# A change to a kernel

A Trainium2 kernel in raw Bass. Each change is traced through the code before it is run; then its result is given, and at the end why.

## The inputs

From the reference program:

~~~python
kernel_name = 'mk_flamingo_gated_d1_seqx_r2_ab2b24'
~~~

The reference program's inputs, by name, type and shape:

~~~text
x: float32 [4, 1024, 512]
ctx_1024: float32 [4, 1024, 512]
mask_BxS2_ik0: int32 [4, 1024]
g_xattn: float32 [1]
g_ffn: float32 [1]
L0_xattn_Wq: float32 [512, 512]
L0_xattn_bq: float32 [512]
L0_xattn_Wk: float32 [512, 512]
L0_xattn_bk: float32 [512]
L0_xattn_Wv: float32 [512, 512]
L0_xattn_bv: float32 [512]
L0_xattn_Wo: float32 [512, 512]
L0_xattn_bo: float32 [512]
L0_ffn_W1: float32 [2048, 512]
L0_ffn_b1: float32 [2048]
L0_ffn_W2: float32 [512, 2048]
L0_ffn_b2: float32 [512]
~~~

## The kernel

This version passes the check below. Parts that the changes do not touch are left out, as marked.

~~~python
from contextlib import ExitStack
import concourse.bass as bass
from concourse import mybir
F32 = mybir.dt.float32
F16 = mybir.dt.float16
BF16 = mybir.dt.bfloat16
I32 = mybir.dt.int32
ALU = mybir.AluOpType
ACT = mybir.ActivationFunctionType
AX = mybir.AxisListType
RMAX = bass.bass_isa.ReduceOp.max
P = 128
B, S, D, H, DK, F = 4, 1024, 512, 16, 32, 2048
TOK = B * S
# ... lines 15 to 17 left out
GH = P // DK
GROUPS = B * H // GH
KT = S // P
KEPT = 16
IN_SPACE, IN_RING = 3, 11
# ... lines 23 to 31 left out
def hold(eng, semaphore, value, passed):
    eng.wait_ge(semaphore, value)
    eng.sem_inc(passed, 1)
# ... lines 35 to 39 left out
def stage_project(nc, d, k):
    with ExitStack() as ctx:
        sb = lambda n, s, t: ctx.enter_context(nc.sbuf_tensor(n, s, t))
        sem = lambda n: ctx.enter_context(nc.semaphore(n))
# ... lines 44 to 68 left out
        RING = 6
        pj = [ctx.enter_context(nc.psum_tensor(f"proj{i}", [P, HALF], F32)) for i in range(RING)]
# ... lines 71 to 76 left out
        projected, evacuated = sem("projected"), sem("evacuated")
# ... lines 78 to 147 left out
        def _(pool):
            pool.sem_inc(cl_ready, 2)
            pool.sem_inc(ch_ready, 1)
# ... lines 151 to 157 left out
            for i, g in enumerate((d["g_xattn"], d["g_ffn"])):
# ... lines 159 to 169 left out
            pool.sem_inc(consts_done, 1)
# ... lines 171 to 182 left out
            pool.sem_inc(fill_done, 1)
            pool.wait_ge(rows_in, 16 * len(rows))
            pool.wait_ge(cl_ready, 3)
            def parts(b, s):
                n = 2 * b + s
                pool.wait_ge(c_loaded[s], 16 * (b + 1))
                hold(pool, projected, OUT * n + 8, pool_passed)
# ... lines 190 to 196 left out
            for g in range(GROUPS // B):
                of = d["key_rows"].rearrange("(b g) r s -> g b r s", b=B)[g]
                row = lambda i, n: key_rows[:, i].rearrange("b (o s) -> b o s", o=1).to_broadcast([B, n, S])
# ... lines 200 to 207 left out
        def _(pe):
            pe.sem_inc(projected, 2 * OUT)
            pe.sem_inc(turned, 2 * DC)
            def product(n, j, lh, ll, rh, rl):
                pe.wait_ge(evacuated, OUT * n + j + 1 + OUT - RING)
                for c in range(DC):
                    for part, (a, w) in enumerate(((lh, rh), (lh, rl), (ll, rh))):
                        last = nc.tensor.matmul(pj[j % RING][:], a(c), w(c), start=(c == 0 and part == 0),
                                                stop=(c == DC - 1 and part == 2))
                last.then_inc(projected, 1)
# ... lines 218 to 224 left out
            with pe.Fori(0, B) as b:
                for s in range(2):
                    n = 2 * b + s
                    pe.wait_ge(cl_ready, n + 3)
                    for e in range(4):
                        sl = slice(e * P, e * P + P)
                        product(n, e, lambda c: k.wh[:, 0, c, sl], lambda c: k.wl[:, 0, c, sl],
                                lambda c: ch[:, s, c], lambda c: cl[:, s, c])
                    pe.wait_ge(lo_done, 2)
                    for t in range(4):
                        sl = slice(t * P, t * P + P)
                        product(n, 4 + t, lambda c: ch[:, s, c, sl], lambda c: cl[:, s, c, sl],
# ... lines 237 to 244 left out
                    for e in range(4):
                        sl = slice(e * P, e * P + P)
                        product(n, 8 + e, lambda c: k.wh[:, 2, c, sl], lambda c: k.wl[:, 2, c, sl],
                                lambda c: xh[:, c], lambda c: xl[:, c])
        @block.scalar
        def _(act):
            act.sem_inc(evacuated, OUT)
            for s in range(2):
                act.sem_inc(stored[s], 16 * STORES)
# ... lines 254 to 261 left out
            def chunk(b, s, last, head=False):
                n = 2 * b + s
                for e in range(4):
                    if head and e == 3:
                        deviation(0)
                    act.wait_ge(projected, OUT * (n + 2) + e + 1)
                    act.wait_ge(km_ready, 4 * n + e + 1)
                    nc.scalar.activation(kf[:, e], pj[e % RING][:], ACT.Identity, scale=1 / W_UP,
                                         bias=k.bk[:, e:e + 1]).then_inc(evacuated, 1)
                def high(c):
                    act.wait_ge(turned, DC * (n + 2) + c + 1)
                    if c == 0:
                        act.wait_ge(projected, OUT * (n + 1) + OUT)
                    nc.scalar.copy(xh[:, c], tp[c % 2][:]).then_inc(xh_ready, 1)
                for t in range(4):
                    act.wait_ge(projected, OUT * (n + 2) + 5 + t)
# ... lines 278 to 281 left out
                    nc.scalar.activation(vf[:, s, t], pj[(4 + t) % RING][:], ACT.Copy, scale=1 / W_UP).then_inc(evacuated, 1)
# ... lines 283 to 299 left out
                for e in range(4):
                    act.wait_ge(projected, OUT * (n + 2) + 9 + e)
                    act.wait_ge(q_lo, 4 * n + e + 1)
                    nc.scalar.activation(qf[:, e], pj[(8 + e) % RING][:], ACT.Identity, scale=1 / W_UP,
# ... lines 304 to 319 left out
        def _(dve):
            dve.sem_inc(xn_ready, 8)
            dve.sem_inc(w_topped, 2)
            dve.sem_inc(keep_ready, 2)
            dve.sem_inc(xl_ready, DC)
            dve.sem_inc(km_ready, 4)
            dve.sem_inc(k_lo, 4)
            dve.sem_inc(rstd_ready, 1)
            dve.sem_inc(q_lo, 4)
# ... lines 329 to 415 left out
def load_stacks(sp, d, k, q, ks, t, loaded):
    part = lambda name: d[name].rearrange("t (h p) s -> t p h s", p=DK)[t]
    for i, name in enumerate(("QH", "QH", "QL")):
        sp.dma_start(q[i * DK:(i + 1) * DK], part(name)).then_inc(loaded, 16)
    for i, name in enumerate(("KH", "KL", "KH")):
        sp.dma_start(ks[i * DK:(i + 1) * DK], part(name)).then_inc(loaded, 16)
# ... lines 422 to 424 left out
def stage_attend(nc, d, k):
    with ExitStack() as ctx:
        out = OutputBuffers(nc, ctx, k)
        sb = lambda n, s, t: ctx.enter_context(nc.sbuf_tensor(n, s, t))
        sem = lambda n: ctx.enter_context(nc.semaphore(n))
        KP = KT // 2
        STEPS = 2 * KP
        SU = STEPS * GH
        MU = GH * S // P
        RING = 3
        NB = 3
# ... lines 436 to 439 left out
        v = [sb(f"v{i}", [P, KT, P], F32) for i in range(NB)]
# ... lines 441 to 443 left out
        xt = sb("max_rows", [P, S], F16)
# ... lines 445 to 451 left out
        ring = [ctx.enter_context(nc.psum_tensor(f"ring{i}", [P, 2, HALF], F32)) for i in range(RING)]
        oacc = ctx.enter_context(nc.psum_tensor("o_acc", [P, HALF], F32))
        dacc = ctx.enter_context(nc.psum_tensor("sum_acc", [P, HALF], F32))
        banks = [r[:, j] for r in ring for j in range(2)] + [oacc[:], dacc[:]]
        loaded = [sem(f"group_loaded{i}") for i in range(NB)]
        rows_landed = [sem(f"max_rows_landed{i}") for i in range(2)]
        x_loaded = [sem(f"x_ahead_loaded{i}") for i in range(2)]
        scores_done, exp_done, pair_done = sem("scores_done"), sem("exp_done"), sem("pair_summed")
        max_scored, max_done = sem("max_scored"), sem("max_done")
        e_ready, x_turned, xt_copied = sem("minus_max_ready"), sem("minus_max_turned"), sem("max_rows_copied")
        pv_done, o_summed, o_taken, sums_taken = sem("pv_done"), sem("o_summed"), sem("o_taken"), sem("sums_taken")
# ... lines 463 to 471 left out
        def units(step):
            count, out = {"S": 0, "M": 0, "V": 0}, []
            for kind in STEP:
                i = count[kind]
                count[kind] += 1
                if kind == "S":
                    out.append(("S", GH * step + i))
# ... lines 479 to 488 left out
        FULL = [u for s in range(STEPS) for u in units(s)]
        RINGED = [u for u in FULL if u[0] != "V"]
        PREPARE = [("M", i) for i in range(MU // 2)] + [("X", 0)] + [("M", i) for i in range(MU // 2, AHEAD)]
        FROM = -len(PREPARE) % RING
        assert len(RINGED) % RING == 0 and OWN <= GH * TURN_OWN and OWN + MU // 2 <= GH * TURN_NEXT
# ... lines 494 to 497 left out
        def steps(eng, body):
            for t in range(GROUPS):
                body(t, t // NB, t % NB, t == 0, t < GROUPS - 1)
        @block.sync
        def _(sp):
            def load(t, buf):
                if t >= 2:
                    sp.wait_ge(scores_done, SU * t)
                if t == 0:
                    sp.sem_inc(loaded[0], 16 * STACK_LOADS)
                else:
                    load_stacks(sp, d, k, qs[buf], ks[buf], t, loaded[buf])
                if t >= 2:
                    sp.wait_ge(pv_done, STEPS * (t - 1) + 2)
# ... lines 512 to 517 left out
            def body(t, u, buf, first, prepare):
                if t + 2 < GROUPS:
                    load(t + 2, (buf + 2) % NB)
# ... lines 521 to 523 left out
                if prepare:
                    max_rows(t + 1, (buf + 1) % NB, 0)
                else:
                    for s in range(2):
                        sp.wait_ge(o_stored[s], 32 * (GROUPS // B + 1))
# ... lines 529 to 543 left out
            store(GROUPS - 1, 1)
            out.sync(nc, sp, d, k, o_stored)
        @block.tensor
        def _(pe):
            def after(kind, i, t):
                if kind == "S":
                    pe.wait_ge(exp_done, SU * (t + 1) + i + 1)
# ... lines 551 to 558 left out
            def maximum(slot, i, buf):
                h, q = head_and_tile(i)
                for j in range(2):
                    for c in range(0, P, DK):
                        last = nc.tensor.matmul(ring[slot][c:c + DK, j], qs[buf][:, h, q * P + c:q * P + c + DK],
                                                ks[buf][:, h, j * HALF:(j + 1) * HALF], tile_position=(0, c), start=True, stop=True)
                last.then_inc(max_scored, 1)
            def turn(slot, x, t):
                pe.wait_ge(e_ready, 2 * t + x + 1)
                for j in range(4):
                    for c in range(0, P, DK):
                        last = nc.tensor.matmul(ring[slot][c:c + DK, 0, j * P:(j + 1) * P], k.extra[:, 4 * x + j, c:c + DK], k.id16[:],
                                                tile_position=(0, c), start=True, stop=True)
                last.then_inc(x_turned, 1)
            def product(s, part, t, buf):
                hf, kp = divmod(s, KP)
                if part < 2:
                    kt = 2 * kp + part
                    if part == 0:
                        pe.wait_ge(exp_done, SU * (t + 1) + GH * (s + 1))
                        if kp == 0:
                            pe.wait_ge(o_taken, 2 * t + hf)
                    for h in range(GH):
                        last = nc.tensor.matmul(oacc[h * DK:(h + 1) * DK], v[buf][:, kt, h * DK:(h + 1) * DK], prob[:, s % 2, h, part],
                                                tile_position=(0, h * DK), start=(kt == 0), stop=(kt == KT - 1))
                    if kt == KT - 1:
                        last.then_inc(o_summed, 1)
                else:
                    pe.wait_ge(pair_done, SU * t + GH * (s + 1))
                    if kp == 0:
                        pe.wait_ge(sums_taken, 2 * t + hf)
                    for h in range(GH):
                        last = nc.tensor.matmul(dacc[h * DK:(h + 1) * DK], k.ones[:], pair[:, s % 2, h],
                                                tile_position=(0, h * DK), start=(kp == 0), stop=(kp == KP - 1))
                    last.then_inc(pv_done, 1)
            def body(t, u, buf, first, prepare):
                at = 0
                seen = [(kind, i, t - 1) for kind, i in (PREPARE if first else RINGED)[-RING:]]
                for kind, i in FULL:
                    if kind == "V":
                        s, part = i
                        if s >= 0:
                            product(s, part, t, buf)
                        elif not first:
                            product(STEPS - 1, part, t - 1, (buf - 1) % NB)
                        continue
                    if kind in "MX" and not prepare:
                        continue
                    after(*seen[-RING])
                    slot = at % RING
                    seen.append((kind, i, t))
                    at += 1
                    if kind == "S":
                        s, h = divmod(i, GH)
                        hf, kp = divmod(s, KP)
                        if kp == 0 and h == 0:
                            pe.wait_ge(rows_landed[hf], 16 * GH * (t + 2))
                        for j in range(2):
                            kt = 2 * kp + j
                            for c in range(0, P, DK):
                                last = nc.tensor.matmul(ring[slot][c:c + DK, j], ks[buf][:, h, kt * P + c:kt * P + c + DK],
                                                        qs[buf][:, h, hf * HALF:(hf + 1) * HALF], tile_position=(0, c), start=True, stop=True)
                        last.then_inc(scores_done, 1)
                    elif kind == "M":
                        if i == 0:
                            pe.wait_ge(loaded[(buf + 1) % NB], 16 * LOADS * (u + 1 + (buf + 1) // NB))
                        maximum(slot, i, (buf + 1) % NB)
                    elif kind == "N":
                        maximum(slot, i, buf)
                    else:
                        turn(slot, i, t + (kind == "X"))
            pe.sem_inc(pv_done, STEPS + 2)
            pe.sem_inc(scores_done, 2 * SU)
            pe.wait_ge(k.group0_loaded, 16 * STACK_LOADS)
            for n, (kind, i) in enumerate(PREPARE):
                if n >= RING:
                    before, j = PREPARE[n - RING]
                    pe.wait_ge(max_done if before == "M" else xt_copied, j + 1)
                if kind == "M":
                    maximum((n + FROM) % RING, i, 0)
                else:
# ... lines 640 to 649 stand in the diff
                for i in range(SU):
                    s, h = divmod(i, GH)
                    pool.wait_ge(exp_done, SU * (t + 1) + i + 1)
                    nc.gpsimd.tensor_tensor(pair[:, s % 2, h], prob[:, s % 2, h, 0], prob[:, s % 2, h, 1], ALU.add).then_inc(pair_done, 1)
            out.weight_maximum(nc, pool)
            for i in range(2):
                pool.wait_ge(x_loaded[i], 16)
                add_output_bias(nc, k, i)
            steps(pool, body)
            out.gpsimd(nc, pool, k)
        @block.scalar
        def _(act):
            def copy_rows(slot, x, t):
                act.wait_ge(rows_landed[x], 16 * GH * (t + 1))
                act.wait_ge(x_turned, 2 * (t + 1) + x + 1)
                nc.scalar.copy(xt[:, x * HALF:(x + 1) * HALF], ring[slot][:, 0]).then_inc(xt_copied, 1)
            def minus_max(half, t):
                act.wait_ge(max_done, MU * t + (half + 1) * MU // 2)
                act.wait_ge(x_turned, 2 * t + half + 1)
                tiles = slice(half * KT // 2, (half + 1) * KT // 2)
                ex = k.extra[:].rearrange("p q (h r) -> p h r q", r=XR)
                nc.scalar.activation(ex[:, :, 0, tiles], mraw[:, half * MU // 2:(half + 1) * MU // 2].rearrange("p (h q) -> p h q", h=GH),
                                     ACT.Copy, scale=-1 / MAX_ROW).then_inc(e_ready, 1)
            def take_out(hf, t):
                n = 2 * t + hf
                act.wait_ge(on_ready, n + 1)
                act.wait_ge(o_summed, n + 1)
                nc.scalar.copy(osum[:], oacc[:]).then_inc(o_taken, 1)
            def high(hf, t):
                n = 2 * t + hf
                bias = k.bv[:, t:t + 1]
                act.wait_ge(on_ready, n + 2)
                act.wait_ge(o_stored[hf], 32 * (t + 1))
                nc.scalar.activation(oh[:, hf], on[:], ACT.Identity, bias=bias).then_inc(oh_ready, 1)
            def body(t, u, buf, first, prepare):
                at = 0
                for kind, i in FULL:
                    if kind == "V" or (kind in "MX" and not prepare):
                        continue
                    slot = at % RING
                    at += 1
                    if kind == "S":
                        s, h = divmod(i, GH)
                        if h == 0:
                            act.wait_ge(pv_done, STEPS * (t + 1) + s + 1)
                        if t == 2 and s < 2 and h == 1:
                            out.load_w(act, d, 0, s)
                        act.wait_ge(scores_done, SU * (t + 2) + i + 1)
                        nc.scalar.activation(prob[:, s % 2, h], ring[slot][:], ACT.Exp, scale=SM_SCALE).then_inc(exp_done, 1)
                        if (s, h) == (TURN_OWN - 1, 3):
                            minus_max(1, t)
                        if (s, h) == (TURN_NEXT - 1, 3) and prepare:
                            minus_max(0, t + 1)
                        if (s, h) == (KP, 3):
                            take_out(0, t)
                        if (s, h) == (0, 3) and not first:
                            take_out(1, t - 1)
                        if (s, h) == (KP + 3, 0):
                            high(0, t)
                        if (s, h) == (3, 0) and not first:
                            high(1, t - 1)
                    elif kind in "XY":
                        copy_rows(slot, i, t + (kind == "X"))
            act.sem_inc(exp_done, SU)
            for x in range(2):
                act.sem_inc(rows_landed[x], 16 * GH)
            for n, (kind, i) in enumerate(PREPARE):
                if kind == "X":
                    minus_max(i, 0)
                    copy_rows((n + FROM) % RING, i, 0)
            steps(act, body)
            take_out(1, GROUPS - 1)
            high(1, GROUPS - 1)
            out.scalar(nc, act, d, k)
        @block.vector
        def _(dve):
            def maximum(slot, i, t):
                half, at = divmod(i, MU // 2)
                dve.wait_ge(max_scored, MU * t + i + 1)
                if at == 0 and t > 0:
                    dve.wait_ge(e_ready, 2 * t + half - 1)
                nc.vector.tensor_reduce(mraw[:, i:i + 1], ring[slot][:], AX.XY, ALU.max).then_inc(max_done, 1)
            def sums_out(hf, t):
                n = 2 * t + hf
                dve.wait_ge(pv_done, STEPS + 2 + STEPS * t + (hf + 1) * KP)
                nc.vector.transpose(sums[:].rearrange("p b j -> p (b j)"), dacc[:]).then_inc(sums_taken, 1)
            def invert(hf, t):
                n = 2 * t + hf
                dve.wait_ge(sums_taken, n + 1)
# ... lines 739 to 744 left out
            def normalize(hf, t):
                n = 2 * t + hf
                dve.wait_ge(rec_ready, n + 1)
                dve.wait_ge(o_taken, n + 1)
                dve.wait_ge(oh_ready, n)
                nc.vector.tensor_tensor(on[:], osum[:], rec[:], ALU.mult).then_inc(on_ready, 1)
            def low(part, hf, t):
                cols = slice(part * HALF // 2, (part + 1) * HALF // 2)
# ... lines 753 to 760 left out
            def body(t, u, buf, first, prepare):
                at = 0
                if t == 2:
                    out.weight_scales(nc, dve, k)
                for s in range(STEPS):
                    m = 0
                    for kind, i in units(s):
                        if kind == "V":
                            continue
                        if kind in "MX" and not prepare:
                            m += kind == "M"
                        else:
                            slot = at % RING
                            at += 1
                            if kind == "N":
                                maximum(slot, i, t)
                            elif kind == "M":
                                maximum(slot, i, t + 1)
                            m += kind in "MN"
                        if kind in "MN" and (s % KP, m - 1) in AFTER:
                            piece = AFTER[s % KP, m - 1]
                            if s >= KP:
                                piece(0, t)
                            elif not first:
                                piece(1, t - 1)
            nc.vector.tensor_reduce(out.w_max[:], k.w_top[:], AX.X, ALU.max).then_inc(out.w_max_ready, 1)
            dve.sem_inc(out.x2_ready, 8)
            dve.sem_inc(x_turned, 2)
            dve.sem_inc(on_ready, 1)
            for hf in range(2):
                dve.sem_inc(o_stored[hf], 32)
            for n, (kind, i) in enumerate(PREPARE):
                if kind == "M":
                    maximum((n + FROM) % RING, i, 0)
            steps(dve, body)
            for piece in (sums_out, invert, spread, normalize, low_first, low_second):
                piece(1, GROUPS - 1)
            out.vector(nc, dve, k, banks)
def load_x(eng, d, k, b, s, loaded):
    eng.dma_start(k.xb[s], d["x"][b].rearrange("(h t p) e -> h p t e", h=2, p=P)[s]).then_inc(loaded, 16)
def add_output_bias(nc, k, s):
    return nc.gpsimd.tensor_tensor(k.xb[s], k.xb[s], k.bo[:].rearrange("p (o e) -> p o e", o=1).to_broadcast([P, 4, D]), ALU.add)
class OutputBuffers:
    def __init__(self, nc, ctx, k):
        sb = lambda n, s, t: ctx.enter_context(nc.sbuf_tensor(n, s, t))
        sem = lambda n: ctx.enter_context(nc.semaphore(n))
        TILES = TOK // P
        self.oh, self.ol = k.wh[:, 0:GH // 2], k.wl[:, 0:GH // 2]
        self.w = sb("ffn_w_in", [P, 2, F], F32)
        self.w_max, self.w_all, self.w_inv = sb("w_max", [P, 2], F32), sb("w_max_all", [P, 2], F32), sb("w_inverse", [P, 2], F32)
        self.stats = sb("ln2_stats", [P, 4, 6], F32)
        self.mv = sb("ln2_mean_var", [P, TILES, 2], F32)
        self.ext = sb("x2_row_extrema", [P, 2, TILES], F32)
        self.std = sb("ln2_std", [P, TILES], F32)
        self.spare = sb("table_spare", [P, 1], F32)
        self.o_in, self.x_loaded, self.w_loaded = ([sem(f"{n}{i}") for i in range(2)] for n in ("o_loaded", "x_again_loaded", "ffn_w_loaded"))
        self.xb_ready, self.projected, self.x2_ready, self.x2_topped = sem("x_bias_ready"), sem("out_projected"), sem("x2_ready"), sem("x2_topped")
        self.stats_done, self.aggr_done, self.std_ready = sem("stats2_done"), sem("aggr2_done"), sem("std2_ready")
        self.w_max_ready, self.w_all_ready, self.w_step = sem("w_max_ready"), sem("w_max_all_ready"), sem("w_scale_step")
        self.w_inv_ready, self.w_clipped, self.w_rounded, self.w_done = sem("w_inverse_ready"), sem("w_clipped"), sem("w_rounded"), sem("w_integers_ready")
        self.end_step = sem("ln2_step")
        self.sums = sb("ln2_sums", [P, TILES], F32)
        self.through = ctx.enter_context(nc.sbuf_tensor("ln2_passed_through", [P, 2, D], BF16))
        self.summed, self.mean_ready, self.squared = sem("ln2_summed"), sem("ln2_mean_ready"), sem("ln2_squared")
    def load_o(self, sp, d, b, s):
        cols = slice(s * HALF, (s + 1) * HALF)
        groups = lambda name: d[name].rearrange("(b g) p t -> b p g t", g=GH)[b]
        sp.dma_start(self.oh[:, s], groups("OH")[:, :, cols]).then_inc(self.o_in[s], 16)
        sp.dma_start(self.ol[:, s], groups("OL")[:, :, cols]).then_inc(self.o_in[s], 16)
    def load_w(self, act, d, b, s):
        w = self.w[:, s] if s == 0 else self.w[:, s].rearrange("p (c e) -> p c e", e=D)
        act.dma_start(w, ffn_piece(d, b, s)).then_inc(self.w_loaded[s], 16)
    def sync(self, nc, sp, d, k, o_stored):
        for b in range(1, B):
            for s in range(2):
                n = 2 * b + s
                sp.wait_ge(o_stored[s], 32 * (GROUPS // B * (b + 1) + 1))
                sp.wait_ge(self.projected, 4 * (n + 1))
                self.load_o(sp, d, b, s)
                sp.wait_ge(self.x2_ready, 4 * (n + 1))
                load_x(sp, d, k, b, s, self.x_loaded[s])
    def weight_maximum(self, nc, pool):
        pool.wait_ge(self.w_max_ready, 1)
        nc.gpsimd.partition_all_reduce(self.w_all[:], self.w_max[:], P, bass.bass_isa.ReduceOp.max).then_inc(self.w_all_ready, 1)
    def gpsimd(self, nc, pool, k):
        def clip_w(b, s):
            pool.wait_ge(self.w_rounded, 2 * b + s + 1)
            nc.gpsimd.tensor_scalar(self.w[:, s], self.w[:, s], MAGIC + 127.0, MAGIC - 127.0, ALU.min, ALU.max).then_inc(self.w_clipped, 1)
        def bias_x(n):
            pool.wait_ge(self.x_loaded[n % 2], 16 * (n // 2))
            add_output_bias(nc, k, n % 2).then_inc(self.xb_ready, 1)
        pool.sem_inc(self.xb_ready, 2)
        for b, chunks in enumerate(((2,), (3,), (4, 5), (6, 7))):
            for s in range(2):
# ... lines 855 to 867 stand in the diff
                    for g in range(GH):
                        a, al = self.oh[:, s, g, t * P:(t + 1) * P], self.ol[:, s, g, t * P:(t + 1) * P]
                        for part, (l, r) in enumerate(((a, k.wh), (a, k.wl), (al, k.wh))):
# ... lines 871 to 876 stand in the diff
        out = k.w_int[:].rearrange("p i (b n) -> p i b n", b=B)
        nc.scalar.activation(self.spare[:], k.eps[:], ACT.Sqrt)
        act.wait_ge(self.w_inv_ready, 1)
        for b, chunks in enumerate(((0, 1), (2, 3), (4,), (5, 6))):
            for s in range(2):
                act.wait_ge(self.w_loaded[s], 16 * (b + 1))
                nc.scalar.activation(self.w[:, s], self.w[:, s], ACT.Identity, scale=self.w_inv[:, s:s + 1], bias=k.magic[:, 0:1]).then_inc(self.w_rounded, 1)
            for s in range(2):
                act.wait_ge(self.w_clipped, 2 * b + s + 1)
                nc.scalar.activation(out[:, s, b], self.w[:, s], ACT.Identity, bias=k.minus_magic[:, 0:1]).then_inc(self.w_done, 1)
                if b + 1 < B:
                    act.wait_ge(self.w_done, 2 * b + s + 1)
                    self.load_w(act, d, b + 1, s)
            for n in chunks:
                self.first_statistics(nc, act, k, n)
        var = self.mv[:].rearrange("p (n t) m -> p n t m", t=4)
        std = self.std[:].rearrange("p (n t) -> p n t", t=4)
        def deviation(first, last):
            many = self.summed_tiles(first)
            act.wait_ge(self.squared, self.tiles_before(last))
            nc.scalar.activation(std[:, first:last, 0:many], var[:, first:last, 0:many, 1], ACT.Sqrt, scale=1.0 / D, bias=k.eps[:, 0:1]).then_inc(self.std_ready, 1)
            act.wait_ge(self.aggr_done, 4 * last - self.tiles_before(last))
            nc.scalar.activation(std[:, first:last, many:4], var[:, first:last, many:4, 1], ACT.Sqrt, bias=k.eps[:, 0:1]).then_inc(self.std_ready, 1)
        deviation(0, self.LATE)
        self.first_statistics(nc, act, k, 2 * B - 1)
        deviation(self.LATE, 2 * B)
        nc.scalar.activation(self.spare[:], k.eps[:], ACT.Gelu)
    LATE = 2 * B - 2
    def summed_tiles(self, n):
        return 3 if n >= self.LATE else 2
    def tiles_before(self, n):
        return sum(self.summed_tiles(i) for i in range(n))
    def first_statistics(self, nc, act, k, n):
        done = self.tiles_before(n)
        groups = [(0, 1), (2,)] if n >= self.LATE else [(0, 1)]
        if n == 2 * B - 1:
            groups = [(0,), (1,), (2,)]
        for tiles in groups:
            for t in tiles:
                act.wait_ge(self.x2_ready, 4 * (n + 2) + t + 1)
                act.wait_ge(self.squared, done + tiles[0])
                nc.scalar.activation(self.through[:, t % 2], k.x2[:, 4 * n + t], ACT.Copy, accum_out=self.sums[:, 4 * n + t:4 * n + t + 1]).then_inc(self.summed, 1)
            for t in tiles:
                act.wait_ge(self.summed, done + t + 1)
                nc.scalar.activation(self.mv[:, 4 * n + t, 0:1], self.sums[:, 4 * n + t:4 * n + t + 1], ACT.Copy, scale=1.0 / D).then_inc(self.mean_ready, 1)
            for t in tiles:
                act.wait_ge(self.mean_ready, done + t + 1)
                nc.scalar.activation(self.through[:, t % 2], k.x2[:, 4 * n + t], ACT.Square, scale=-1.0, bias=self.mv[:, 4 * n + t, 0:1],
                                     accum_out=self.mv[:, 4 * n + t, 1:2]).then_inc(self.squared, 1)
    def weight_scales(self, nc, dve, k):
        dve.wait_ge(self.w_all_ready, 1)
        nc.vector.tensor_scalar(k.w_scale[:], self.w_all[:], 1 / 127.0, 1e-8, ALU.mult, ALU.max).then_inc(self.w_step, 1)
        dve.wait_ge(self.w_step, 1)
        nc.vector.reciprocal(self.w_inv[:], k.w_scale[:]).then_inc(self.w_inv_ready, 1)
    def vector(self, nc, dve, k, banks):
        stats, mv, ext, std = self.stats, self.mv, self.ext, self.std
        for n in range(2 * B):
            s = n % 2
            own = self.summed_tiles(n)
            dve.wait_ge(self.xb_ready, n + 1)
            def residual(t):
                dve.wait_ge(self.projected, 4 * (n + 2) + t + 1)
                nc.vector.scalar_tensor_tensor(out=k.x2[:, 4 * n + t], in0=banks[4 * s + t], scalar=k.gate_up[:, 0:1],
                                               in1=k.xb[s][:, t], op0=ALU.mult, op1=ALU.add).then_inc(self.x2_ready, 1)
            def statistics(t):
                dve.wait_ge(self.x2_ready, 4 * (n + 2) + t + 1)
                if t == own and n > 0:
                    dve.wait_ge(self.aggr_done, 4 * n - self.tiles_before(n))
                nc.vector.bn_stats(stats[:, t], k.x2[:, 4 * n + t]).then_inc(self.stats_done, 1)
            def extrema(t, many):
                dve.wait_ge(self.x2_ready, 4 * (n + 2) + t + many)
                for m, op in enumerate((ALU.max, ALU.min)):
                    nc.vector.tensor_reduce(ext[:, m, 4 * n + t:4 * n + t + many], k.x2[:, 4 * n + t:4 * n + t + many], AX.X, op,
                                            negate=(m == 1)).then_inc(self.x2_topped, 1)
            def aggregate():
                dve.wait_ge(self.stats_done, 4 * (n + 1) - self.tiles_before(n + 1))
                for t in range(own, 4):
                    nc.vector.bn_aggr(mv[:, 4 * n + t], stats[:, t]).then_inc(self.aggr_done, 1)
            if n < 2 * B - 1:
                for t in range(4):
# ... lines 957 to 977 left out
        for m, op in enumerate((ALU.add, ALU.subtract)):
            nc.vector.tensor_tensor(k.top2[:, :, m], ext[:, m], k.shift2[:], op)
def stage_up(nc, d, k):
    with ExitStack() as ctx:
        sb = lambda n, s, t: ctx.enter_context(nc.sbuf_tensor(n, s, t))
        sem = lambda n: ctx.enter_context(nc.semaphore(n))
        TILES, TC = TOK // P, TOK // S
        PER = TILES // TC
        UNITS = TC * FC
        NG, NX, NQ = 8, 8, 2
# ... lines 988 to 990 left out
        RING = 4
        ring = [ctx.enter_context(nc.psum_tensor(f"hid{i}", [P, 2, HALF], F32)) for i in range(RING)]
# ... lines 993 to 1009 left out
        STORED = UNITS - KEPT
        RINGED = STORED + NG
        slot = lambda u: u % NG if u < RINGED else u - STORED
        gelu = lambda u: k.kept[:, slot(u)]
# ... lines 1014 to 1016 left out
        run_of = lambda u: SPLIT // 2 + u // 2 if u < SPLIT else len(HALVES) + next(r for r, (first, n) in enumerate(RUNS) if first <= u < first + n)
        turned, spread = ring[0][0:2, 0, 0:P], ring[1][:, 0, 0:2]
        @block.sync
        def _(sp):
# ... lines 1021 to 1028 left out
            for at in range(IN_SPACE):
                load_hidden(sp, d, k, at)
# ... lines 1031 to 1060 left out
        def _(dve):
# ... lines 1062 to 1072 left out
            for r, (half, first, n) in enumerate(HALVES):
                dve.wait_ge(gelu_done, done(half, first + n - 1))
                run = k.kept[:, first:first + n, 0:HALF] if half == "A" else k.kept[:, first:first + n, HALF:S]
                nc.vector.tensor_reduce(k.toph[:, r, 0:1], run, AX.XY, ALU.max)
                nc.vector.tensor_reduce(k.toph[:, r, 1:2], run, AX.XY, ALU.min, negate=True).then_inc(top_step, 1)
            for r, (first, n) in enumerate(RUNS, len(HALVES)):
                dve.wait_ge(gelu_done, done("H", first + n - 1))
                run = k.kept[:, slot(first):slot(first) + n].rearrange("p n t -> p (n t)")
# ... lines 1081 to 1083 left out
        def _(pe):
            par.across(nc, pe, k, turned, spread)
            keep_warm(nc, ring[RING - 1][:, 1], k.w_int[:, 0, 0:P], k.w_int[:, 0, 0:HALF], 9)
            for n, (kind, i) in enumerate(FLOW):
                if n >= RING:
                    before, j = FLOW[n - RING]
# ... lines 1090 to 1093 left out
                out = ring[n % RING]
                if kind == "T":
# ... lines 1096 to 1102 left out
                    if i < PER // 2:
                        keep_warm(nc, ring[RING - 1][:, 1], k.w_int[:, 0, 0:P], k.w_int[:, 0, 0:HALF], 3)
                    continue
# ... lines 1106 to 1114 left out
            pe.wait_ge(gelu_done, done("H", UNITS - RING))
            keep_warm(nc, ring[(len(FLOW) - RING) % RING][:, 0], k.w_int[:, 0, 0:P], k.w_int[:, 0, 0:HALF], 70)
        @block.scalar
        def _(act):
# ... lines 1119 to 1127 left out
            for tiles in range(4):
                scale(tiles)
            tiles = 4
            for n, (kind, i) in enumerate(FLOW):
                src = ring[n % RING]
                if kind == "T":
                    if tiles < EARLY:
                        scale(tiles)
                        tiles += 1
# ... lines 1137 to 1143 left out
                    continue
# ... lines 1145 to 1150 left out
                cols = {"A": slice(0, HALF), "B": slice(HALF, S), "H": slice(0, S)}[kind]
                nc.scalar.activation(gelu(i)[:, cols], src[:].rearrange("p j t -> p (j t)")[:, cols], ACT.Gelu,
                                     bias=k.b1[:, i % FC:i % FC + 1], scale=par.both).then_inc(gelu_done, 1)
class Params:
    def __init__(self, nc, ctx, name):
# ... lines 1156 to 1159 left out
        self.top_ready = ctx.enter_context(nc.semaphore(f"{name}_top_ready"))
        self.top_turned = ctx.enter_context(nc.semaphore(f"{name}_top_turned"))
        self.diag_ready = ctx.enter_context(nc.semaphore(f"{name}_top_diagonal_ready"))
        self.all_ready = ctx.enter_context(nc.semaphore(f"{name}_top_all_ready"))
        self.step = ctx.enter_context(nc.semaphore(f"{name}_params_step"))
# ... lines 1165 to 1198 left out
LOADED = [o for o in ORDER if o[0] < 2 * B - 2]
def kept_piece(k, n, q):
    return k.kept[:, q * HQ:(q + 1) * HQ, (n % 2) * HALF:(n % 2 + 1) * HALF]
def loaded_piece(k, at):
    slot = at % IN_RING
    return k.g_in[:, slot] if slot < IN_SPACE else kept_piece(k, *ORDER[slot - IN_SPACE])
def load_hidden(sp, d, k, at):
    n, q = LOADED[at]
    sp.dma_start(loaded_piece(k, at), d["G"][n // 2].rearrange("m p t -> p m t")[:, q * HQ:(q + 1) * HQ, (n % 2) * HALF:(n % 2 + 1) * HALF]).then_inc(k.g_loaded[at % IN_RING], 16)
def stage_down(nc, d, k):
    with ExitStack() as ctx:
        sb = lambda n, s, t: ctx.enter_context(nc.sbuf_tensor(n, s, t))
        sem = lambda n: ctx.enter_context(nc.semaphore(n))
        CH = 2 * B
        Q, NG = HQ, IN_RING
        NQ = FC // Q
        PARTS = [(0, 0, 1), (0, 1, 1), (0, 2, 2)] + [(c, q * Q, Q) for c in range(CH) for q in range(NQ) if c + q > 0]
        last_part = lambda n, q: max(i for i, (c, m, _) in enumerate(PARTS) if (CHUNKS[c], m // Q) == (n, q))
# ... lines 1217 to 1219 left out
        banks = [ctx.enter_context(nc.psum_tensor(f"down{i}", [P, D], F32)) for i in range(8)]
        turned, spread = banks[6][0:2, 0:P], banks[7][:, 0:2]
        assert KEPT == FC
        def piece(i):
            c, m, many = PARTS[i]
            n, q = CHUNKS[c], m // Q
            if (n, q) in LOADED:
                at = LOADED.index((n, q))
                return loaded_piece(k, at)[:, m - q * Q:m - q * Q + many], at
# ... lines 1229 to 1234 left out
        def _(sp):
            for at in range(IN_SPACE, len(LOADED)):
                sp.wait_ge(quantized, last_part(*(LOADED[at - NG] if at >= NG else ORDER[at - IN_SPACE])) + 1)
                load_hidden(sp, d, k, at)
# ... lines 1239 to 1244 left out
        def _(pool):
            for c, n in enumerate(CHUNKS[:-1]):
# ... lines 1247 to 1250 left out
        def _(dve):
# ... lines 1252 to 1254 left out
            def clip(i):
                src, at = piece(i)
                if at is not None:
                    dve.wait_ge(k.g_loaded[at % NG], 16 * (at // NG + 1))
# ... lines 1259 to 1263 left out
            def finish(c, t):
# ... lines 1265 to 1269 left out
                nc.vector.scalar_tensor_tensor(out=tile, in0=banks[4 * (c % 2) + t][:], scalar=gs[:, 0:1],
                                               in1=tile, op0=ALU.mult, op1=ALU.add).then_inc(y_ready, 1)
            clip(0)
            for i, (c, m, _) in enumerate(PARTS):
# ... lines 1274 to 1285 left out
        def _(act):
            for i, (c, m, many) in enumerate(PARTS):
# ... lines 1288 to 1293 left out
        def _(pe):
            par.across(nc, pe, k, turned, spread)
            keep_warm(nc, banks[5][:], k.w_int[:, 1, 0:P], k.w_int[:, 1, 0:HALF], 12)
            def product(c, m, t):
                return nc.tensor.matmul(banks[4 * (c % 2) + t][:], hq[c % 2][:, m, t * P:(t + 1) * P],
                                        k.w_int[:, 1, m * D:(m + 1) * D], start=(m == 0), stop=(m == FC - 1))
            for i, (c, first, many) in enumerate(PARTS):
# ... lines 1301 to 1303 left out
                if i < len(PARTS) - 1:
                    for m in range(first, first + many):
                        for t in range(4):
                            last = product(c, m, t)
                    if first + many == FC:
                        last.then_inc(multiplied, 1)
                else:
                    for t in range(4):
                        for m in range(first, first + many):
                            last = product(c, m, t)
                        last.then_inc(tile_multiplied, 1)
def build(nc, d):
# ... lines 1316 to 1318 left out
    with ExitStack() as ctx:
# ... lines 1320 to 1329 left out
        k.top2 = sb("xn2_extrema", [P, TOK // P, 2], F32)
        k.rstd2, k.shift2 = sb("ln2_rstd", [P, TOK // P], F32), sb("ln2_shift", [P, TOK // P], F32)
        k.x2 = sb("x2", [P, TOK // P, D], F32)
        k.w_int = sb("ffn_w_int", [P, 2, DC * F], BF16)
        with ExitStack() as attention:
# ... lines 1335 to 1338 left out
            with ExitStack() as inner:
                si = lambda n, s, t: inner.enter_context(nc.sbuf_tensor(n, s, t))
                k.bq, k.bk, k.bv = si("bq_cols", [P, DC], F32), si("bk_cols", [P, DC], F32), si("bv_cols", [P, GROUPS], F32)
# ... lines 1342 to 1346 left out
                k.q_rows = si("query_row_consts", [XR, GH, S], F16)
                k.extra = si("minus_max_cols", [P, KT, GH * XR], F16)
                k.parts_stored = [inner.enter_context(nc.semaphore(f"parts_stored{i}")) for i in range(2)]
                k.group0_loaded = inner.enter_context(nc.semaphore("group0_loaded"))
                stage_project(nc, d, k)
                stage_attend(nc, d, k)
        k.kept = sb("gelu_kept", [P, KEPT, S], F32)
# ... lines 1354 to 1359 left out
        k.g_loaded = [ctx.enter_context(nc.semaphore(f"g_loaded{i}")) for i in range(IN_RING)]
# ... lines 1361 to 1363 left out
_SCRATCH = {"QH": ((GROUPS, P, S), F16), "QL": ((GROUPS, P, S), F16), "KH": ((GROUPS, P, S), F16), "KL": ((GROUPS, P, S), F16),
            "V": ((GROUPS, P, KT, P), F32), "key_rows": ((GROUPS, XR, S), F16), "OH": ((GROUPS, P, S), F16),
            "OL": ((GROUPS, P, S), F16), "G": ((TOK // S, FC, P, S), F32)}
def kernel(**inputs):
# ... lines 1368 to 1370 left out
    a = {n: np.asarray(v) for n, v in inputs.items()}
# ... lines 1372 to 1380 left out
    for name, v in layout.items():
        arrays[f"in_{name}"] = np.ascontiguousarray(v)
        d[name] = nc.dram_tensor(f"in_{name}", v.shape, mybir.dt.from_np(v.dtype), kind="ExternalInput").ap()
    for name, (shape, dt) in _SCRATCH.items():
        d[name] = nc.dram_tensor(f"scratch_{name}", shape, dt, kind="Internal").ap()
    d["out"] = nc.dram_tensor("out", (B, S, D), F32, kind="ExternalOutput").ap()
# ... lines 1387 to 1389 left out
~~~

## The check

Each version is built for the chip and then run in the instruction-level simulator with its race detector on. The run must end, and the outputs must be finite and agree with the reference within bounds. A version can fail by a data race, a semaphore race, a deadlock, NaN or inf, wrong values, a read of memory that it has not written, or a refusal by the build. The simulator fills memory that was never written with NaN and refuses most reads of bytes that still belong to an earlier tile.

## Change 1, to the kernel above

~~~diff
--- before.py
+++ after.py
@@ -640,10 +640,17 @@
                     turn((n + FROM) % RING, i, 0)
             pe.wait_ge(loaded[0], 16 * LOADS)
             steps(pe, body)
-            for part in range(3):
+            ended = [u for u in FULL if u[0] in "SNY"]
+            left = {2 * slot + j: next((exp_done, SU * GROUPS + i + 1) for at, (kind, i) in reversed(list(enumerate(ended))) if kind == "S" and at % RING == slot)
+                    for slot in range(RING) for j in range(2)}
+            left = {bank: (semaphore, value + SU) for bank, (semaphore, value) in left.items()}
+            out.tensor(nc, pe, k, banks, left, range(0, 2))
+            for part in range(2):
                 product(STEPS - 1, part, GROUPS - 1, (GROUPS - 1) % NB)
-            pe.wait_ge(exp_done, SU * (GROUPS + 1))
-            out.tensor(nc, pe, k, banks, {6: (o_taken, 2 * GROUPS), 7: (sums_taken, 2 * GROUPS)})
+            out.tensor(nc, pe, k, banks, left, range(2, 4))
+            product(STEPS - 1, 2, GROUPS - 1, (GROUPS - 1) % NB)
+            left.update({6: (o_taken, 2 * GROUPS), 7: (sums_taken, 2 * GROUPS)})
+            out.tensor(nc, pe, k, banks, left, range(4, TOK // P))
         @block.gpsimd
         def _(pool):
             def body(t, u, buf, first, prepare):
@@ -855,13 +862,18 @@
                 clip_w(b, s)
             for n in chunks:
                 bias_x(n)
-    def tensor(self, nc, pe, k, banks, free):
-        pe.sem_inc(self.projected, 8)
+    def tensor(self, nc, pe, k, banks, free, tiles):
+        if tiles[0] == 0:
+            pe.sem_inc(self.projected, 8)
         for b in range(B):
             for s in range(2):
                 n = 2 * b + s
+                if not 4 * n <= tiles[-1] or 4 * n + 3 < tiles[0]:
+                    continue
                 pe.wait_ge(self.o_in[s], 32 * (b + 1))
                 for t in range(4):
+                    if 4 * n + t not in tiles:
+                        continue
                     pe.wait_ge(self.x2_ready, 4 * n + t + 1)
                     if b == 0 and 4 * s + t in free:
                         pe.wait_ge(*free[4 * s + t])
@@ -871,6 +883,8 @@
                             last = nc.tensor.matmul(banks[4 * s + t], l, r[:, 3, g], start=(g == 0 and part == 0),
                                                     stop=(g == GH - 1 and part == 2))
                     last.then_inc(self.projected, 1)
+        if tiles[-1] < TOK // P - 1:
+            return
         pe.wait_ge(self.x2_ready, 8 * B + 1)
         keep_warm(nc, banks[0], k.wh[:, 3, 0, 0:P], k.wh[:, 3, 1], 28)
     def scalar(self, nc, act, d, k):
~~~

### Trace

1. Hunks in order.
 - Hunk 1, PE tail of `stage_attend`. The single `out.tensor` call after `product(STEPS - 1, 0..2)` and `pe.wait_ge(exp_done, SU * (GROUPS + 1))` is removed. A dict `left` gives banks 0 to 5 a wait on `exp_done`. Tiles 0 and 1 are projected before the last products, tiles 2 and 3 after parts 0 and 1, and tiles 4 onward after part 2. Banks touched: `ring[0..2]`, `oacc` (6), `dacc` (7).
 - Hunk 2, `OutputBuffers.tensor`. A `tiles` range is added, `sem_inc(projected, 8)` becomes conditional, and chunks and tiles outside the range are skipped.
 - Hunk 3, same method. An early return comes before `keep_warm` unless the range ends at the last tile.

2. Constants. B = 4, H = 16, DK = 32, S = 1024, P = 128. So GH = 4, GROUPS = 16, KT = 8, KP = 4, STEPS = 8, SU = 32, RING = 3, and TOK // P = 32. `banks` lists ring0 j0, j1, ring1 j0, j1, ring2 j0, j1, oacc, dacc.

3. Tile selection. For `range(0, 2)`: n = 0 passes `4 * n <= 1` and 3 < 0 is false, so t = 0, 1 are emitted; n = 1 gives 4 <= 1 false and is skipped, as are all later chunks. For `range(2, 4)`: n = 0 passes (3 < 2 is false), t = 2, 3 are emitted, and n = 1 is skipped. For `range(4, 32)`: n = 0 has 3 < 4 and is skipped; n = 1 emits tiles 4 to 7, a middle n = 4 emits 16 to 19, n = 7 emits 28 to 31. Each tile is emitted exactly once, in the old order. This closes.

4. `projected`. The 8 is added only when `tiles[0] == 0`, so once. Tile 0 then brings it to 9, which `dve.wait_ge(self.projected, 4 * (n + 2) + t + 1)` expects for n = 0, t = 0. The last tile brings 8 + 32 = 40 = 4 * 9 + 3 + 1. The counts agree. The early return skips only `x2_ready` at 33 and the warm-up matmuls, and the last call has `tiles[-1]` = 31 and still reaches them.

5. Does the early call wait for something behind the missing products? `pe.wait_ge(self.o_in[s], 32 * (b + 1))` for n = 0 needs 32 on `o_in[0]`. That load concerns batch 0, groups 0 to 3, guarded in the SP body at t = 15 by `sp.wait_ge(o_stored[s], 32 * (GROUPS // B + 1))` = 160, that is, four stores' worth above the initial 32. Those groups ended long before. The lines that issue the load are left out, so its exact place on the SP queue cannot be checked. `x2_ready` starts at 8 through `dve.sem_inc(out.x2_ready, 8)`, so tile 0's wait for 1 and tile 1's wait for 2 pass at once.

6. Which ring unit last held each slot? In the last group `prepare` is false, so M and X are skipped, matching `ended = [u for u in FULL if u[0] in "SNY"]`. The `at` counter of `body` starts at 0 and advances once per such unit, the same enumeration. The own-half turn happens at step TURN_OWN; the assertion `OWN <= GH * TURN_OWN` bounds the N units, but the numeric constants and the `units` lines are left out. Whichever S is found, its index i lies between 0 and 31. SU = 32 S units spread over the steps guarantee that one exists; if the tail is S only, i is 29, 30 and 31 for the three slots.

7. What values does `exp_done` take? ACT starts with `act.sem_inc(exp_done, SU)`, giving 32. Each S unit's Exp has `.then_inc(exp_done, 1)`, 32 per group. After group t, unit i, the value is 32 + 32t + i + 1. For t = 0, i = 0 it is 33; for t = 7, i = 15 it is 272; for t = 15, i = 31 it is 544. This fits `after`'s `SU * (t + 1) + i + 1`, the Pool wait of the same form, and the removed `pe.wait_ge(exp_done, SU * (GROUPS + 1))` = 544.

8. What do the new waits ask? The first comprehension gives `SU * GROUPS + i + 1` = 512 + i + 1. For the last group, t + 1 = 16 = GROUPS, so this value already contains the initial 32. With i = 29 it is 542, with i = 31 it is 544. The next line, `left = {bank: (semaphore, value + SU) ...}`, adds another 32: 574 for i = 29, 575 for 30, 576 for 31. Even i = 0 would give 545, above the maximum of 544.

9. Is the wait really executed? In the `range(0, 2)` call b = 0, s = 0, t = 0, and key 0 is in `free`, so `pe.wait_ge(*free[4 * s + t])` becomes `pe.wait_ge(exp_done, 545 or more)`. Can another increment supply the difference? The printed increments of `exp_done` are the ACT `sem_inc` and the Exp in `body`, and both loops are finite. After `steps(act, body)`, ACT runs `take_out(1, GROUPS - 1)`, whose `act.wait_ge(o_summed, n + 1)` needs part 1 of the last product. That product stands behind the stuck PE wait. Nothing after it on ACT increments `exp_done` either.

10. Consequence on other engines. DVE stops at `sums_out(1, 15)`, which waits for `pv_done` from part 2 of the last product. SP stops at `store(GROUPS - 1, 1)`, whose data come from those DVE pieces, or at its later waits. Pool has run its pair additions and reaches `out.gpsimd`, which cannot advance PE. No engine frees PE.

11. Remaining places. Banks 6 and 7 are written only in the third call, with `left.update({6: (o_taken, 32), 7: (sums_taken, 32)})`. Counts: `o_taken` reaches 32 after take_out(1, 15), and `sums_taken` after sums_out(1, 15); both follow the products in program order, so those waits are sound. In the second call, oacc is complete and only banks 2 and 3 are written, while the accumulating groups in banks 6 and 7 stay untouched. The Trainium skill's page on PSUM says `first_mm` clears bits in its own 2 KiB bank only, so the interleaving does not spoil the open `dacc` group. `product(STEPS - 1, ...)` still has its own waits, `exp_done` at 544 among them. The operands of the new calls are the same matmul shapes as before, so no legality question arises.

12. Weighing. The tile ranges, the `projected` count and the bank interleaving hold. The `exp_done` threshold is 32 too high, on every schedule, at the first projection tile: it asks for at least 545 where only 544 can ever arrive. No printed line lets a race come before it, because the first reordered matmul stands behind this wait. The forecast is a hang.

Verdict before the run: it deadlocks (chance of passing: 2 in 100).

### Result

The version deadlocked.

~~~text
DeadlockException: Deadlock detected!
simulate(): machine quiescent with 45 timeline(s) still parked — deadlock:
  core 0 I-14098: parked on SemWait { wait: SyncWait { sync_type: semaphore, id: 182, ant_name: Some("exp_done"), wait_mode: sem_ge_imm, wait_value: Some(574), wait_reg: None }, receive_overhead_ns: 29 }
  core 0 I-15605: parked on SemWait { wait: SyncWait { sync_type: semaphore, id: 168, ant_name: Some("w_rounded"), wait_mode: sem_ge_imm, wait_value: Some(1), wait_reg: None }, receive_overhead_ns: 35 }
~~~

## Trying a fix

Step 8 already found this fault. The message's PE wait on `exp_done` for 574 is 512 + 29 + 1 plus the `SU` of 32 that the second `left` line adds again; step 7 caps the semaphore at 544. The `w_rounded` line shows another engine parked as well.

~~~diff
--- before.py
+++ after.py
@@ -644,5 +644,4 @@
             left = {2 * slot + j: next((exp_done, SU * GROUPS + i + 1) for at, (kind, i) in reversed(list(enumerate(ended))) if kind == "S" and at % RING == slot)
                     for slot in range(RING) for j in range(2)}
-            left = {bank: (semaphore, value + SU) for bank, (semaphore, value) in left.items()}
             out.tensor(nc, pe, k, banks, left, range(0, 2))
             for part in range(2):
~~~

Without the second `SU`, bank 0 waits for 542, and the largest possible threshold is 544, which ACT reaches without the last products. The waits still follow the last Exp read of each slot. Tiles 0 to 3 need only the first eight counts of `x2_ready` and the batch 0 loads. The remaining risk is the left-out place of those loads on SP, or a release by a turn after the last S unit; the 29 in the message makes the latter unlikely. Chance of passing: 90 in 100.

The patched version passed the check.

The run confirms that the second `SU` was the fault, and that the split calls and the load behind `o_in[0]` finish in the simulator; the patched version was not run on a chip. The patch cures the fault: each ring bank waits for the Exp that last read it. It gives up no part of the change, and no other printed place adds the initial count twice. The forecast's remark on a turn after the last S unit is a guess at the left-out `units` lines.

## Why change 1 failed

A wait above the sum of all increments never passes; the rule is arithmetic in the code. Before the change, `pe.wait_ge(exp_done, SU * (GROUPS + 1))` counted the initial SU once and stood after the last products, so it held back nothing that ACT needed. A chip would hang too (not run); the Trainium skill's page on debugging hangs names unsatisfiable semaphore waits as a usual cause.

The trace in hindsight. The decisive steps are 7 to 9, and they hold. Step 6 left open which unit last held each slot because the `units` lines are left out; the wait that PE met names i = 29, in line with its S-only tail, and step 8 had covered every i by its lower bound. Step 5 could not see where the `o_in` load is issued; PE was parked past that wait, so it did not block. Step 10's placing of SP rested partly on left-out lines. The patched version settles the split calls and the bank interleaving of step 11 in the simulator only.

To carry over. When a change adds a wait on a semaphore that starts with a credit, add up all its increments, and check whether the formula's t + 1 already carries the credit before adding it again.
